# A change to a kernel

A Trainium2 kernel in raw Bass. Each change is traced through the code before it is run; then its result is given, and at the end why.

## The inputs

From the reference program:

~~~python
kernel_name = 'mk_gnn_preln_d4_gnn_r16_8eb32e'
~~~

The reference program's inputs, by name, type and shape:

~~~text
x: float32 [3125, 256]
src: int32 [103125]
dst: int32 [103125]
edge_type_64: int32 [103125]
edge_type_8: int32 [103125]
node_type_4: int32 [3125]
L0_gnn_k_linears: float32 [4, 256, 256]
L0_gnn_q_linears: float32 [4, 256, 256]
L0_gnn_v_linears: float32 [4, 256, 256]
L0_gnn_a_linears: float32 [4, 256, 256]
L0_gnn_relation_att: float32 [8, 4, 64, 64]
L0_gnn_relation_msg: float32 [8, 4, 64, 64]
L0_gnn_relation_pri: float32 [8, 4]
L0_gnn_skip: float32 [4]
L1_gnn_weight: float32 [256, 256]
L1_gnn_attn_l: float32 [4, 64]
L1_gnn_attn_r: float32 [4, 64]
L2_gnn_W_gc: float32 [256, 256]
L2_gnn_b_gc: float32 [256]
L2_gnn_W_res: float32 [256, 256]
L2_gnn_b_res: float32 [256]
L2_gnn_Wg: float32 [256, 64]
L2_gnn_bg: float32 [64]
L2_gnn_w1: float32 [64, 256, 512]
L2_gnn_b1: float32 [64, 512]
L2_gnn_w2: float32 [64, 512, 256]
L2_gnn_b2: float32 [64, 256]
L2_gnn_gamma: float32 [256]
L2_gnn_beta: float32 [256]
L3_gnn_query_emb: float32 [256]
L3_gnn_Wq: float32 [256, 256]
L3_gnn_bq: float32 [256]
L3_gnn_Wk: float32 [256, 256]
L3_gnn_bk: float32 [256]
L3_gnn_Wv: float32 [256, 256]
L3_gnn_bv: float32 [256]
L3_gnn_rel_w: float32 [64, 64]
L3_gnn_Wo: float32 [256, 256]
L3_gnn_bo: float32 [256]
L3_gnn_gamma: float32 [256]
L3_gnn_beta: float32 [256]
~~~

## The kernel

This version passes the check below. Parts that the changes do not touch are left out, as marked.

~~~python
import concourse.bass as bass
from concourse import mybir
from contextlib import ExitStack, contextmanager
F32, BF16, I32, U32 = mybir.dt.float32, mybir.dt.bfloat16, mybir.dt.int32, mybir.dt.uint32
ALU, ACT, AX = mybir.AluOpType, mybir.ActivationFunctionType, mybir.AxisListType
P = 128
N, E, D = 3125, 103125, 256
H, DK = 4, 64
NT, R8, R64 = 4, 8, 64
NB = -(-N // P)
NBP = NB + 1
NP = NBP * P
# ... lines 13 to 26 left out
EX, HID, CAP = 64, 512, 1024
NTILE = N * 2 // P + EX
SLOTS = NTILE * P
# ... lines 30 to 55 left out
def rows(t, start, count=P):
    return t[bass.ds(start, count), :]
def at_least(eng, sem, count):
    if not isinstance(count, int) or count > 0:
# ... lines 60 to 64 left out
def run_ahead(eng, times, body):
    body(0, True)
    with eng.Fori(1, times - 1) as i:
        body(snap(eng, i + 0), True)
    body(times - 1, False)
def snap(eng, v):
    return v if isinstance(v, int) else eng.snap(v)
# ... lines 72 to 91 left out
def layer0_nodes(nc, A, T, K):
    with Stage(nc, "l0n") as S:
# ... lines 94 to 159 left out
        w_in, ra_in, rk_ps, rk_done = S.sem("w_in"), S.sem("ra_in"), S.sem("rk_ps"), S.sem("rk_done")
# ... lines 161 to 178 left out
        def _(sp):
# ... lines 180 to 198 left out
            for w, a in ((wq, "q"), (wk, "k"), (wv, "v")):
                sp.dma_start(w[:, :, :, :].rearrange("p t c n -> p (t c) n"),
                             A[f"L0_gnn_{a}_linears"].rearrange("t (c p) n -> p (t c) n", p=P)).then_inc(w_in, 16)
# ... lines 202 to 205 left out
            def load(i):
                for u in range(2):
                    at_least(sp, x_used[u], i)
                    r = snap(sp, (2 * i + u) * P)
                    sp.dma_start(x[:, u, :], rows(T["x0"], r)).then_inc(x_in[u], 16)
                    sp.dma_start(mk[:, u, :], rows(T["tmask"], r)).then_inc(x_in[u], 16)
            def step(i, more):
                n = snap(sp, i + 1)
                if more:
                    load(n)
                for u in range(2):
                    r = snap(sp, (2 * i + u) * P)
# ... lines 218 to 220 left out
                    sp.dma_start(rows(T["q0"], r), q3[:, u, :, :].rearrange("p j n -> p (j n)")).then_inc(tab_out[u], 16)
                    sp.dma_start(rows(T["table0"].rearrange("(n r) c -> n (r c)", r=R8), r),
# ... lines 223 to 227 left out
            sp.dma_start(T["xslot"][0:SLOTS, :].rearrange("(b p) n -> p b n", p=P), zero[:, :].unsqueeze(1).to_broadcast([P, NTILE, D])).then_inc(stored, 16)
# ... lines 229 to 232 left out
            with sp.Fori(2, STEPS - 1) as i:
                step(snap(sp, i + 0), True)
# ... lines 235 to 240 left out
        def _(pool):
# ... lines 242 to 267 left out
            for i in range(NI):
                e0 = pool.value_load(K["items"][0:1, 0, i:i + 1], min_val=0, max_val=E)
                pool.dma_start(K["recs"][:, i, :, :].rearrange("p g c -> p (g c)"),
                               T["rec"][bass.ds(e0, EW), :].rearrange("(p g) c -> p (g c)", g=G)).then_inc(recs_in, 16)
            pool.wait_ge(recs_in, 16 * (NI + 1))
        @block.vector
        def _(dve):
# ... lines 275 to 376 left out
            def onehots(k):
                at_least(dve, oh_used, k)
                c0 = snap(dve, k * (HS * HG))
                for c in range(HS):
                    for out, w, v in ((ohl, P, lof), (ohh, NBP, hif)):
                        last = dve.tensor_tensor(out[c].rearrange("p (g k) -> p g k", g=HG), K["iota"][0:EC, 0:w].unsqueeze(1).to_broadcast([EC, HG, w]),
                                                 v[:, bass.ds(c0 + c * HG, HG)].unsqueeze(2).to_broadcast([EC, HG, w]), ALU.is_equal)
                last.then_inc(oh_built, 1)
            def masked(i):
                for u in range(2):
                    dve.wait_ge(x_in[u], snap(dve, (i + 1) * 32))
                    normalise(nc, dve, x[:, u, :], st[:, u, :], mv[:, u, :], h[:, u, :], var_ready[u], root_ready[u], snap(dve, i + 1))
# ... lines 389 to 393 left out
            def step(i, more):
                n = snap(dve, i + 1)
                if more:
                    masked(n)
                for u in range(2):
                    at_least(dve, tab_out[u], snap(dve, i * 32))
# ... lines 400 to 414 left out
            with dve.Fori(FIRST, STEPS - 1) as i:
                step(snap(dve, i + 0), True)
                onehots(snap(dve, i - (FIRST - 1)))
# ... lines 418 to 423 left out
        def _(pe):
# ... lines 425 to 430 left out
            pe.wait_ge(w_in, 48)
            pe.wait_ge(rk_done, 2)
            def turn_rows(i):
                for u in range(2):
                    pe.wait_ge(hm_ready[u], snap(pe, i + 1))
                    at_least(pe, hT_ready, snap(pe, 2 * i + u))
# ... lines 437 to 439 left out
            def step(i, more):
                n = snap(pe, i + 1)
                pe.wait_ge(hT_ready, snap(pe, 2 * i + 2))
# ... lines 443 to 454 left out
                for u in range(2):
                    for c in range(8):
                        k, j, hh = c // 4, c // 2 % 2, c % 2
                        at_least(pe, big_out, snap(pe, i * 16 + (u * 8 + c - 1)))
# ... lines 459 to 472 left out
            def degrees(k):
                pe.wait_ge(oh_built, snap(pe, k + 1))
# ... lines 475 to 486 left out
            with pe.Fori(FIRST, STEPS - 1) as i:
                step(snap(pe, i + 0), True)
                degrees(snap(pe, i - FIRST))
# ... lines 490 to 493 left out
        def _(act):
            def roots(i):
                for u in range(2):
                    root(nc, act, mv[:, u, :], K["eps"], var_ready[u], root_ready[u], snap(act, i + 1))
            def turned(i):
                for u in range(2):
                    act.wait_ge(t_ps[u], snap(act, i + 1))
                    act.activation(hT[:, :, u, :], pT[:, :, :], ACT.Copy).then_inc(hT_ready, 1)
            def step(i, more):
                n = snap(act, i + 1)
# ... lines 504 to 512 left out
                for u in range(2):
                    at_least(act, tab_out[u], snap(act, i * 32))
                    for c in range(8):
                        k, hd = c // 4, c % 4
                        act.wait_ge(big_ps, snap(act, i * 16 + (u * 8 + c + 1)))
                        act.activation(tab[:, u, :, k, hd * DK:(hd + 1) * DK], pB[c % 2][:, :, :], ACT.Copy).then_inc(big_out, 1)
                    act.wait_ge(big_out, snap(act, i * 16 + (u * 8 + 8)))
# ... lines 520 to 528 left out
def attention_items(nc, name, table, ridx, q, agg, T, K, rel=None):
    with Stage(nc, name) as S:
# ... lines 531 to 588 left out
        def live(m):
            return 0 <= m < NBT
        @block.sync
        def _(sp):
# ... lines 593 to 610 left out
            def load_queries(n):
                b0 = sp.value_load(K["items"][0:1, 1, n:n + 1], min_val=0, max_val=NB * P)
                if n >= QS:
                    sp.wait_ge(qe_ps, n - QS + 1)
                sp.dma_start(qb[:, n % QS, :, :].rearrange("p j n -> p (j n)"), q[bass.ds(b0, P), :]).then_inc(q_in[n % QS], 16)
            def store(n):
                b0 = sp.value_load(K["items"][0:1, 1, n:n + 1], min_val=0, max_val=NB * P)
                ends = sp.value_load(K["items"][0:1, 5, n:n + 1], min_val=0, max_val=1)
                sp.wait_ge(item_done, n + 1)
                sp.dma_start(agg[bass.ds(b0, P), :], acc[:, n % BI, :, :].rearrange("p h c -> p (h c)"), cond=ends).then_inc(stored[n % BI], 16)
            load_rows(0)
            load_queries(0)
            if first:
                for h in range(H):
                    sp.dma_start(K["pen"][bass.ds(h, BI * G, H), :, 1:P + 1], T["drow"].rearrange("(m k) p -> k m p", k=BI * G)).then_inc(pen_in, 16)
# ... lines 626 to 636 left out
        def _(pool):
# ... lines 638 to 647 left out
            for n in range(NI):
# ... lines 649 to 651 left out
                for g in range(G):
                    pool.indirect_dma_start(kv[:, n % SK, g, :], None, table[:, :],
                                            bass.IndirectOffsetOnAxis(ap=K["recs"][:, n, g, ridx:ridx + 1], axis=0)).then_inc(kv_ready[n % SK], 16)
        @block.vector
        def _(dve):
# ... lines 657 to 755 left out
            for t in range(-BI, NI + BI):
# ... lines 757 to 765 left out
                if live(m) and j == 1:
# ... lines 767 to 770 left out
                if live(m) and j == 1:
# ... lines 772 to 775 left out
                if live(m) and j == 0:
                    run_max(m)
                if live(m) and j == 1:
# ... lines 779 to 781 left out
                if live(m) and j == 0:
                    run_ends(m)
                if live(m) and j == 1:
# ... lines 785 to 795 left out
        def _(pe):
# ... lines 797 to 864 left out
            for t in range(-BI, NI + BI):
                m, j = divmod(t, BI)
                n = t + BI
                if live(m) and j == 0:
                    turn_scores(m)
                if live(m) and j == 1:
# ... lines 871 to 873 left out
                if live(m) and j == 0:
# ... lines 875 to 879 left out
        def _(act):
# ... lines 881 to 917 left out
            for t in range(0, NI + 1):
                m, j = divmod(t, BI)
                y = t - 1
                if live(m) and j == 1:
# ... lines 922 to 925 left out
                if live(m) and j == 0:
# ... lines 927 to 929 left out
def layer12_nodes(nc, A, T, K, M):
    WX = D + 2 * H
    with Stage(nc, "l12n") as S:
# ... lines 933 to 978 left out
        def _(sp):
# ... lines 980 to 985 left out
            for t in range(NBP):
                sp.wait_ge(tb_ready, t + 1)
                sp.dma_start(rows(T["table1"], t * P), tb[:, t % TB, :]).then_inc(tb_out[t % TB], 16)
                sp.dma_start(rows(T["tablel"], t * P), tb[:, t % TB, D:D + H]).then_inc(tb_out[t % TB], 16)
# ... lines 990 to 998 left out
        def _(pool):
# ... lines 1000 to 1002 left out
            for t in range(NBP):
                j = t // GW
                pool.indirect_dma_start(gd[:, t, :], None, T["table1"][:, :], bass.IndirectOffsetOnAxis(ap=di[:, t:t + 1], axis=0)).then_inc(g_in[j], 16)
                pool.indirect_dma_start(gs[:, t, :], None, T["tablel"][:, :], bass.IndirectOffsetOnAxis(ap=si[:, t:t + 1], axis=0)).then_inc(g_in[j], 16)
# ... lines 1007 to 1203 left out
def sum_items(nc, name, table, A, T, K, M):
    with Stage(nc, name) as S:
# ... lines 1206 to 1220 left out
        def _(pool):
# ... lines 1222 to 1225 left out
            for i in range(NI):
# ... lines 1227 to 1229 left out
                for g in range(G):
                    pool.indirect_dma_start(row[:, s, g, 0:D], None, table[:, :],
                                            bass.IndirectOffsetOnAxis(ap=idx[:, i, g:g + 1], axis=0)).then_inc(row_ready[s], 16)
# ... lines 1233 to 1274 left out
        def _(act):
            for i in range(NI):
                s, n = turn(i)
                b = act.value_load(K["items"][0:1, 2, i:i + 1], min_val=0, max_val=NB)
# ... lines 1279 to 1281 left out
                last = act.activation(all_agg[:, bass.ds(b, 1), :].rearrange("p b c -> p (b c)"), acc[:, s, :], ACT.Copy)
                last.then_inc(filed[s], 1)
        @block.sync
        def _(sp):
# ... lines 1286 to 1290 left out
            sp.dma_start(M["bg"][:, :], A["L2_gnn_bg"].rearrange("(o n) -> o n", o=1).to_broadcast([P, EX])).then_inc(next_in, 16)
            sp.wait_ge(next_in, 16 * 6)
def route(nc, A, T, K, M):
    with Stage(nc, "gate") as S:
# ... lines 1295 to 1299 left out
        lg = S.sb("lg", [P, NBP, EX])
        v8 = S.sb("v8", [P, NBP, 8])
        i8 = S.sb("i8", [P, NBP, 8], U32)
        live = S.sb("live", [P, NBP])
# ... lines 1304 to 1307 left out
        oh = S.sb("oh", [P, 2, EX, NBP], BF16)
        picked = S.sb("picked", [P, EX, NBP])
        again = S.sb("again", [P, EX, NBP])
        upto = S.sb("upto", [P, EX, NBP], BF16)
        before = S.sb("before", [P, P], BF16)
        ones = S.sb("ones", [P, P], BF16)
        ps = S.sb("ps", [P, EX, NBP])
        pr = S.sb("pr", [P, 2, EX, NBP])
# ... lines 1316 to 1322 left out
        to = S.sb("to", [P, NBP, 2], I32)
        cc = S.sb("cc", [EX, 1])
        s8 = S.sb("s8", [EX, CAP // P])
        nt = S.sb("nt", [EX, 1])
        ts = S.sb("ts", [EX, 2])
        dg = S.sb("dg", [EX, EX])
        ji = S.sb("ji", [EX, NTILE], I32)
        jf = S.sb("jf", [EX, NTILE])
        s8i = S.sb("s8i", [EX, CAP // P], I32)
        sr = S.sb("sr", [P, EX])
        tf = S.sb("tf", [1, 2, NTILE])
        EB = EX // 4
# ... lines 1335 to 1347 left out
        def _(pool):
# ... lines 1349 to 1351 left out
            pool.iota(ji[:, :], pattern=[[1, NTILE]], base=0, channel_multiplier=0)
# ... lines 1353 to 1358 left out
            for t in range(NBP):
                for k in range(2):
                    pool.indirect_dma_start(T["xslot"][:, :], bass.IndirectOffsetOnAxis(ap=to[:, t, k:k + 1], axis=0), xx[:, t, :], None).then_inc(sent, 16)
            pool.wait_ge(sent, 16 * 2 * NBP)
        @block.vector
        def _(dve):
            dve.tensor_scalar(rd[:, :], agg[:, :, D], 1.0, None, ALU.max).then_inc(clipped, 1)
            dve.tensor_tensor(bias[:, 0, :], bias[:, 0, :], bias[:, 1, :], ALU.add)
            dve.tensor_reduce(live[:, :], K["mask"][:, :, 0, :], AX.X, ALU.add)
# ... lines 1368 to 1378 left out
            def logits(t):
                dve.wait_ge(l_ps, t + 1)
                dve.tensor_tensor(lg[:, t, :], pL[t % 2][:, 0:EX], bg[:, :], ALU.add).then_inc(lg_ready, 1)
# ... lines 1382 to 1399 left out
            alive = live[:, :].unsqueeze(2).to_broadcast([P, NBP, 2])
# ... lines 1401 to 1404 left out
            for k in range(2):
                last = dve.tensor_tensor(oh[:, k, :, :], K["iota"][:, 0:EX].unsqueeze(2).to_broadcast([P, EX, NBP]),
                                         ef[:, :, k].unsqueeze(1).to_broadcast([P, EX, NBP]), ALU.is_equal)
# ... lines 1408 to 1418 left out
            dve.tensor_scalar(cc[:, :], pCount[0:EX, 0:1], float(CAP), None, ALU.min)
# ... lines 1420 to 1423 left out
            dve.tensor_copy(ts[:, 0:1], pFirst[0:EX, 0:1])
            dve.drain()
            dve.tensor_tensor(ts[:, 1:2], ts[:, 0:1], nt[:, :], ALU.add)
            dve.tensor_scalar(dg[:, :], K["ident"][0:EX, 0:EX], ts[:, 0:1], float(FAR), ALU.mult, ALU.mult)
# ... lines 1428 to 1431 left out
            dve.tensor_copy(sr[:, :], pBase[:, 0:EX])
            dve.tensor_scalar(tf[:, 0, :], pTiles[0:1, 0:NTILE], float(EX - 1), None, ALU.min)
            dve.tensor_scalar(tf[:, 1, :], pTiles[0:1, 0:NTILE], float(EX), None, ALU.is_lt)
            dve.drain()
            dve.tensor_copy(K["tiles"][:, :, :], tf[:, :, :])
# ... lines 1437 to 1442 left out
            dve.tensor_tensor(pr[:, :, :, :], oh[:, :, :, :], ps[:, :, :].unsqueeze(1).to_broadcast([P, 2, EX, NBP]), ALU.mult)
# ... lines 1444 to 1476 left out
        @block.scalar
        def _(act):
            act.wait_ge(clipped, 1)
            act.activation(rd[:, :], rd[:, :], ACT.Sqrt).then_inc(rooted, 1)
            def turned(t):
                act.wait_ge(t_ps, t + 1)
                if t >= 2:
                    act.wait_ge(xx_ps, t - 1)
                act.activation(mT[:, t % 2, :, :].rearrange("p c k -> p (c k)"), pT[t % 2][:, :], ACT.Copy).then_inc(mT_ready, 1)
            def turned_xx(t):
                act.wait_ge(t2_ps, t + 1)
                if t >= 2:
                    act.wait_ge(l_ps, t - 1)
                act.activation(xT[:, t % 2, :, :].rearrange("p c k -> p (c k)"), pT2[t % 2][:, 0:2 * P], ACT.Copy).then_inc(xT_ready, 1)
            for t in range(NBP + 2):
                if t < NBP:
                    turned(t)
                if 0 <= t - 2 < NBP:
                    turned_xx(t - 2)
            act.wait_ge(dv_ready, 1)
            act.activation(ev[:, :], dv[:, :], ACT.Exp).then_inc(ev_ready, 1)
        @block.tensor
        def _(pe):
            def turn(t):
                pe.wait_ge(mh_ready, t + 1)
                if t >= 2:
                    pe.wait_ge(mT_ready, t - 1)
                for c in range(4):
                    x = mh[:, t % 2, c * P:(c + 1) * P] if c < 2 else h2[:, t, (c - 2) * P:(c - 1) * P]
                    last = pe.transpose(pT[t % 2][:, c * P:(c + 1) * P], x, K["ident"][:, :])
                last.then_inc(t_ps, 1)
            def residual(t):
                pe.wait_ge(mT_ready, t + 1)
                if t >= 2:
                    pe.wait_ge(xx_ready, t - 1)
                for c in range(4):
                    last = pe.matmul(pXX[t % 2][:, 0:D], mT[:, t % 2, c, :], w[:, c, :], start=(c == 0), stop=(c == 3))
                last.then_inc(xx_ps, 1)
            def turn_xx(t):
                pe.wait_ge(xx_ready, t + 1)
                if t >= 2:
                    pe.wait_ge(xT_ready, t - 1)
                for c in range(2):
                    last = pe.transpose(pT2[t % 2][:, c * P:(c + 1) * P], xx[:, t, c * P:(c + 1) * P], K["ident"][:, :])
                last.then_inc(t2_ps, 1)
            def logits(t):
                pe.wait_ge(xT_ready, t + 1)
                if t >= 2:
                    pe.wait_ge(lg_ready, t - 1)
                for c in range(2):
                    last = pe.matmul(pL[t % 2][:, 0:EX], xT[:, t % 2, c, :], wg[:, c, :], start=(c == 0), stop=(c == 1))
                last.then_inc(l_ps, 1)
            for t in range(NBP + 3):
                if t < NBP:
                    turn(t)
                if 0 <= t - 1 < NBP:
                    residual(t - 1)
                if 0 <= t - 2 < NBP:
                    turn_xx(t - 2)
                if 0 <= t - 3 < NBP:
                    logits(t - 3)
            pe.wait_ge(bf_ready, 1)
            pe.wait_ge(consts, 1)
            pe.wait_ge(upto_ready, 1)
            pe.matmul(pCount[0:EX, 0:1], upto[:, :, NBP - 1], ones[:, 0:1], start=True, stop=True).then_inc(count_ps, 1)
            flat = lambda a: a.rearrange("p e t -> p (e t)")
            pe.wait_ge(lg_ready, NBP)
            for b in range(4):
                out = wide[:, b, 0:EB * NBP]
                e = slice(b * EB, (b + 1) * EB)
                pe.matmul(out, before[:, :], flat(oh[:, 0, e, :]), start=True, stop=False)
                pe.matmul(out, before[:, :], flat(oh[:, 1, e, :]), start=False, stop=False)
                last = pe.matmul(out, ones[:, :], flat(upto[:, e, :]), start=False, stop=True)
            last.then_inc(rank_ps, 1)
            pe.wait_ge(nt_ready, 1)
            pe.matmul(pFirst[0:EX, 0:1], K["upper"][0:EX, 0:EX], nt[:, :], start=True, stop=True).then_inc(first_ps, 1)
            pe.wait_ge(dg_ready, 1)
            pe.matmul(pBase[:, 0:EX], K["ones"][0:EX, :], dg[:, :], start=True, stop=True)
            pe.matmul(pTiles[0:1, 0:NTILE], K["ones"][0:EX, 0:1], jf[:, :], start=True, stop=True).then_inc(base_ps, 1)
def experts(nc, A, T, K):
# ... lines 1557 to 1562 stand in the diff
        b2 = S.sb("b2", [P, U, D])
        x = S.sb("x", [P, U, D])
        xT = S.sb("xT", [P, U, 2, P])
        b1T = S.sb("b1T", [P, U, HC])
        h1 = S.sb("h1", [P, U, HC, P])
        y = S.sb("y", [P, U, D])
        zero = S.sb("zero", [P, D])
        pX = [S.ps(f"pX{u}", [P, 4, P]) for u in range(2)]
        pH = [S.ps(f"pH{u}", [P, HC, P]) for u in range(2)]
        pY = [S.ps(f"pY{u}", [P, 512]) for u in range(2)]
        w_in, stored = S.sems_of("w_in", U), S.sems_of("stored", U)
        x_ps, xT_ready, h_ps, h_ready, y_ps, y_ready = (S.sem(k) for k in ("x_ps", "xT_ready", "h_ps", "h_ready", "y_ps", "y_ready"))
        turn, zeroed, dump = S.sem("turn"), S.sem("zeroed"), S.sem("dump")
        block = S.block()
        def need(eng, sem, i, u):
            at_least(eng, sem, snap(eng, i * U + (u + 1)))
        @block.sync
        def _(sp):
# ... lines 1581 to 1600 stand in the diff
                    if not (isinstance(i, int) and i == NTILE // U - 1):
                        load(i + 1, u)
            step(0)
            with sp.Fori(1, NTILE // U - 1) as i:
                step(i)
            step(NTILE // U - 1)
            sp.wait_ge(dump, 16)
            for u in range(U):
                sp.wait_ge(stored[u], 16 * (NTILE // U))
        @block.gpsimd
        def _(pool):
            pool.memset(zero[:, :], 0.0).then_inc(zeroed, 1)
        @block.tensor
        def _(pe):
            def turn_rows(i, u):
                pe.wait_ge(w_in[u], snap(pe, (i + 1) * 80))
                need(pe, xT_ready, *((i, u - 2) if u >= 2 else (i - 1, u + U - 2)))
                for c in range(2):
                    pe.transpose(pX[u % 2][:, c, :], x[:, u, bass.ds(c, P, 2)], K["ident"][:, :])
                pe.transpose(pX[u % 2][:, 2, 0:HC], b1[:, u, :], K["ident"][0:HC, 0:HC]).then_inc(x_ps, 1)
            def hidden(i, u):
                need(pe, xT_ready, i, u)
                need(pe, h_ready, *((i, u - 2) if u >= 2 else (i - 1, u + U - 2)))
                for m in range(HC):
                    for c in range(2):
                        last = pe.matmul(pH[u % 2][:, m, :], w1[:, u, c, m * P:(m + 1) * P], xT[:, u, c, :], start=(c == 0), stop=(c == 1))
                last.then_inc(h_ps, 1)
            def result(i, u):
                need(pe, h_ready, i, u)
                need(pe, y_ready, *((i, u - 2) if u >= 2 else (i - 1, u + U - 2)))
                for m in range(HC):
                    last = pe.matmul(pY[u % 2][:, 0:D], h1[:, u, m, :], w2[:, u, m, :], start=(m == 0), stop=(m == HC - 1))
                last.then_inc(y_ps, 1)
            def step(i):
                turn_rows(i, 0)
                for u in range(U):
                    if u + 1 < U:
                        turn_rows(i, u + 1)
                    hidden(i, u)
                    if u > 0:
                        result(i, u - 1)
                result(i, U - 1)
            repeat(pe, NTILE // U, step)
        @block.scalar
        def _(act):
            def step(i):
                for u in range(U):
                    need(act, h_ps, i, u)
                    need(act, xT_ready, i, u)
                    need(act, y_ps, i - 1, u)
                    for m in range(HC):
                        last = act.activation(h1[:, u, m, :], pH[u % 2][:, m, :], ACT.Gelu, bias=b1T[:, u, m:m + 1])
                    last.then_inc(h_ready, 1)
            repeat(act, NTILE // U, step)
        @block.vector
        def _(dve):
            def turned(i, u):
                need(dve, x_ps, i, u)
                need(dve, h_ready, i - 1, u)
                dve.tensor_copy(b1T[:, u, :], pX[u % 2][:, 2, 0:HC])
                dve.tensor_copy(xT[:, u, :, :], pX[u % 2][:, 0:2, :]).then_inc(xT_ready, 1)
            def result(i, u):
                at_least(dve, stored[u], snap(dve, i * 16))
                need(dve, y_ps, i, u)
                dve.tensor_tensor(y[:, u, :], pY[u % 2][:, 0:D], b2[:, u, :], ALU.add).then_inc(y_ready, 1)
            def step(i):
                turned(i, 0)
                for u in range(U):
                    if u + 1 < U:
                        turned(i, u + 1)
                    if u > 0:
                        result(i, u - 1)
                result(i, U - 1)
            repeat(dve, NTILE // U, step)
def combine(nc, A, T, K, M):
    with Stage(nc, "comb") as S:
        U = 4
        QB = (7, 7, 6, 6)
        Q0 = (0, 7, 14, 20)
        xx = M["xx"]
# ... lines 1681 to 1712 left out
        def _(pool):
            for t in range(NBP):
                if t >= U:
                    pool.wait_ge(y_done, t - U + 1)
                for k in range(2):
                    pool.indirect_dma_start(ya[:, t % U, k, :], None, T["yslot"][:, :], bass.IndirectOffsetOnAxis(ap=K["slot"][:, t, k:k + 1], axis=0)).then_inc(y_in[t % U], 16)
# ... lines 1719 to 1786 left out
def layer3_nodes(nc, A, T, K, M):
    with Stage(nc, "l3n") as S:
# ... lines 1789 to 1820 left out
        def _(sp):
# ... lines 1822 to 1824 left out
            for t in range(NBP):
                sp.wait_ge(kv_ready, t + 1)
                sp.dma_start(rows(T["table3"], t * P), kv[:, t % R, :, :].rearrange("p k n -> p (k n)")).then_inc(kv_out[t % R], 16)
                sp.wait_ge(q_split, t + 1)
                sp.dma_start(rows(T["q3"], t * P), q3[:, t % R, :, :].rearrange("p j n -> p (j n)")).then_inc(q_out[t % R], 16)
# ... lines 1830 to 1963 left out
def output(nc, A, T, K, out):
    with Stage(nc, "fin") as S:
# ... lines 1966 to 1983 left out
        w_in, gb_in = S.sem("w_in"), S.sem("gb_in")
# ... lines 1985 to 2069 left out
        def _(pe):
# ... lines 2071 to 2087 left out
            pe.wait_ge(w_in, 32)
# ... lines 2089 to 2095 left out
        def _(act):
            act.dma_start(w[:, :, :], A["L3_gnn_Wo"].rearrange("(c p) n -> p c n", p=P)).then_inc(w_in, 16)
            act.dma_start(bo[:, :], A["L3_gnn_bo"].rearrange("(o n) -> o n", o=1)).then_inc(w_in, 16)
# ... lines 2099 to 2111 left out
SCRATCH = {"x0": ([NP, D], F32), "rec": ([EP, 4], I32), "tmask": ([NP, 2 * NT], F32), "itemf": ([NI, 4], F32),
# ... lines 2113 to 2115 left out
           "xslot": ([SLOTS + 2 * NBP * P, D], F32), "yslot": ([SLOTS + P, D], F32), "x3": ([NP, D], F32), "h3": ([NP, D], F32),
           "q3": ([NP, 3 * D], BF16), "table3": ([NP, 2 * D], F32), "rel": ([R64, 3 * DK], BF16), "drow": ([NI * G, P], BF16), "erow": ([NI * G, P], BF16), "agg3": ([NP, H * HV], F32)}
DEBUG = False
def build(nc, A, out):
    ctx = ExitStack()
    with ctx:
        T = {k: nc.dram_tensor(f"t_{k}", s, d, **({"kind": "ExternalOutput"} if DEBUG else {})).ap() for k, (s, d) in SCRATCH.items()}
        sb = lambda name, shape, dt=F32: ctx.enter_context(nc.sbuf_tensor(f"k_{name}", shape, dt))
        K = {"ident": sb("ident", [P, P]), "ones": sb("ones", [P, P]), "upper": sb("upper", [P, P]), "iota": sb("iota", [P, P]),
# ... lines 2125 to 2130 left out
             "slot": sb("slot", [P, NBP, 2], I32), "share": sb("share", [P, NBP, 2]), "tiles": sb("tiles", [1, 2, NTILE], I32)}
# ... lines 2132 to 2134 left out
        with ExitStack() as held:
            on = lambda name, shape: held.enter_context(nc.sbuf_tensor(f"moe_{name}", shape, F32))
            M = {"xx": on("xx", [P, NBP, D])}
            with ExitStack() as front:
                on = lambda name, shape: front.enter_context(nc.sbuf_tensor(f"moe_{name}", shape, F32))
                M |= {"agg": on("agg", [P, NBP, D + 1]), "h2": on("h2", [P, NBP, D]), "w": on("w", [P, 4, D]),
                      "wg": on("wg", [P, 2, EX]), "bias": on("bias", [P, 2, D]), "bg": on("bg", [P, EX])}
# ... lines 2142 to 2166 left out
~~~

## The check

Each version is built for the chip and then run in the instruction-level simulator with its race detector on. The run must end, and the outputs must be finite and agree with the reference within bounds. A version can fail by a data race, a semaphore race, a deadlock, NaN or inf, wrong values, a read of memory that it has not written, or a refusal by the build. The simulator fills memory that was never written with NaN and refuses most reads of bytes that still belong to an earlier tile. The race detector takes semaphore waits and drains, with what follows from them, as order. Queue order serves between TensorE's matmuls and transposes, except in the row-tile case below; on another engine it does not order a compute instruction's write after an earlier compute instruction's read, whatever the distance. It also counts as data races, when nothing orders them, two engines on one PSUM bank and 32-partition quadrant, reads included; two matmuls from different row tiles of one tiling mode into one bank and quadrant; and two Pool instructions in which different Q7 cores both read or both write the same 16 partitions, the cores being counted from each operand's start partition. A wait on an engine's compute instruction covers its earlier compute instructions. Most reads of SBUF or PSUM bytes last written under another tensor's name are refused, padding included.

## Change 1, to the kernel above

~~~diff
--- before.py
+++ after.py
@@ -1557,6 +1557,7 @@
     with Stage(nc, "exp") as S:
         HC = HID // P
         U = 8
+        TURNS = NTILE // U
         w1 = S.sb("w1", [P, U, 2, HID])
         w2 = S.sb("w2", [P, U, HC, D])
         b1 = S.sb("b1", [HC, U, P])
@@ -1581,20 +1582,20 @@
             sp.wait_ge(zeroed, 1)
             sp.dma_start(T["yslot"][SLOTS:SLOTS + P, :], zero[:, :]).then_inc(dump, 16)
             def load(i, u):
-                e = sp.value_load(K["tiles"][0:1, 0, bass.ds(i * U + u, 1)], min_val=0, max_val=EX - 1)
-                live = sp.value_load(K["tiles"][0:1, 1, bass.ds(i * U + u, 1)], min_val=0, max_val=1)
+                e = sp.value_load(K["tiles"][0:1, 0, bass.ds(i + u * TURNS, 1)], min_val=0, max_val=EX - 1)
+                live = sp.value_load(K["tiles"][0:1, 1, bass.ds(i + u * TURNS, 1)], min_val=0, max_val=1)
                 need(sp, y_ready, i - 1, u)
                 sp.sem_inc(turn, 1)
-                sp.dma_start(w1[:, u, :, :], A["L2_gnn_w1"][bass.ds(e, 1), :, :].rearrange("e (p c) n -> p (e c) n", c=2), cond=live).then_inc(w_in[u], 16)
-                sp.dma_start(w2[:, u, :, :], A["L2_gnn_w2"][bass.ds(e, 1), :, :].rearrange("e (c p) n -> p (e c) n", p=P), cond=live).then_inc(w_in[u], 16)
-                sp.dma_start(x[:, u, :], rows(T["xslot"], snap(sp, (i * U + u) * P)), cond=live).then_inc(w_in[u], 16)
+                sp.dma_start(w1[:, u, :, :], A["L2_gnn_w1"][bass.ds(e, 1), :, :].rearrange("e (p c) n -> p (e c) n", c=2), **({} if isinstance(i, int) and i == 0 else {"cond": live})).then_inc(w_in[u], 16)
+                sp.dma_start(w2[:, u, :, :], A["L2_gnn_w2"][bass.ds(e, 1), :, :].rearrange("e (c p) n -> p (e c) n", p=P), **({} if isinstance(i, int) and i == 0 else {"cond": live})).then_inc(w_in[u], 16)
+                sp.dma_start(x[:, u, :], rows(T["xslot"], snap(sp, (i + u * TURNS) * P)), **({} if isinstance(i, int) and i == 0 else {"cond": live})).then_inc(w_in[u], 16)
                 sp.dma_start(b1[:, u, :], A["L2_gnn_b1"][bass.ds(e, 1), :].rearrange("e (m p) -> (e m) p", p=P)).then_inc(w_in[u], 16)
-                sp.dma_start(b2[:, u, :], A["L2_gnn_b2"][bass.ds(e, 1), :].to_broadcast([P, D]), cond=live).then_inc(w_in[u], 16)
+                sp.dma_start(b2[:, u, :], A["L2_gnn_b2"][bass.ds(e, 1), :].to_broadcast([P, D]), **({} if isinstance(i, int) and i == 0 else {"cond": live})).then_inc(w_in[u], 16)
             for u in range(U):
                 load(0, u)
             def step(i):
                 for u in range(U):
-                    r = snap(sp, (i * U + u) * P)
+                    r = snap(sp, (i + u * TURNS) * P)
                     need(sp, y_ready, i, u)
                     sp.sem_inc(turn, 1)
                     sp.dma_start(rows(T["yslot"], r), y[:, u, :]).then_inc(stored[u], 16)
~~~

### Trace

1. The diff in order.
 - `TURNS = NTILE // U` adds a Python integer and no buffer.
 - In `load`, both `value_load` calls index `K["tiles"]` with `i + u * TURNS` instead of `i * U + u`.
 - The loads of `w1`, `w2`, `x` and `b2` drop `cond=live` when `i` is the Python integer 0. They keep it otherwise.
 - The `x` load reads `xslot` rows from `(i + u * TURNS) * P`.
 - `b1` is unchanged and still has no condition.
 - In `step`, the `yslot` row `r` takes the same new index.
 - Semaphores `w_in`, `y_ready`, `stored`, `turn` and the slots numbered by `u` are untouched.

2. Does the new index cover every tile exactly once? N*2 = 6250, and 6250 // 128 = 48, so NTILE = 48 + 64 = 112, SLOTS = 14336 and TURNS = 14. Slot u=0 takes tiles 0 to 13, u=1 takes 14 to 27, and u=7 takes 98 to 111. Since 8 * 14 = 112 there is no remainder. First trip i=0 gives 0, 14, 28, 42, 56, 70, 84, 98. Middle trip i=6 gives 6, 20, ..., 104. Last trip i=13 gives 13, 27, ..., 111. The mapping is one to one.

3. Does any access run out of bounds? `sp.Fori(1, NTILE // U - 1)` runs i = 1..12, and its `load(i + 1, u)` reaches turn 13. The largest tile index is 13 + 98 = 111, inside `tiles` of width 112. The largest row start is 111 * 128 = 14208, and 14208 + 128 = 14336 = SLOTS. Both `xslot` and `yslot` hold at least that. The final integer call `step(13)` issues no load, by `i == NTILE // U - 1`.

4. Do loads and stores still speak of the same tile? During `step(i)`, slot u stores `y[:, u]` to row (i + 14u) * 128. The data came from `load(i, u)`, which read tile i + 14u for the expert, `x` and both biases. The other engines use only `u` for buffers and `i` for counts. `need` still waits for i * 8 + u + 1, which counts processed pieces rather than tile numbers. For i=1, u=3 the store waits for `y_ready` >= 12, and that piece is number 12 in issue order. The count is right although the tile is 43.

5. Why might the first turn matter? Tiles are packed live first, since `ts` holds each expert's first tile and its end. About 6250 rows over 64 experts occupy at least 49 tiles and at most 112. Under the new mapping the first turn includes tile 98, and perhaps 70 and 84, which can be dead. With `cond=live` a skipped load would leave `w1`, `w2`, `x` and `b2` of that slot unwritten, and PE would read NaN. The changed lines issue these four loads without a condition for integer 0. `for u in range(U): load(0, u)` passes exactly that integer, so all eight slots are filled before any use.

6. Are the bytes loaded for a dead tile finite? The expert is `tf[:, 0, :]`, held to EX - 1 = 63 by `ALU.min`, so weights and biases come from a real expert. Flag 1 is the comparison with 64. The `x` rows of tile 98 start at 12544. The layer 0 DMA writes `T["xslot"][0:SLOTS, :]` with `zero`, all NTILE blocks, so those rows hold zeros rather than unwritten memory. The wait on that DMA is in omitted lines, but it is one DMA over live and dead tiles alike, and padding rows of live tiles already rely on it. The scatter in `route` ends with `pool.wait_ge(sent, 16 * 2 * NBP)`. The fresh reads need no other producer.

7. What happens at later dead turns? `load(1, u)` from `step(0)` has i = 1, so the condition returns. Inside Fori, `isinstance(i, int)` is false and short-circuits, which also gives `cond`. A dead tile reuses the slot's last weights and rows. For u=5, with tile 70 live and tile 80 dead, the leftovers are finite. For u=7, the turn 0 load supplies finite leftovers even if all fourteen tiles are dead. `b1` is refreshed from expert 63 and is also finite. A live tile reloads all four buffers under the same flag, so it never mixes old weights with new rows.

8. Can these dead results reach an output? They go to the dead tile's own `yslot` rows. Combine gathers through `K["slot"]`, whose real entries belong to live tiles because `live` and the expert bases come from the same table. The rows are finite in any case. The dump block at SLOTS is written separately and its address is unchanged. No live row is overwritten, by the one-to-one map of step 2.

9. Do semaphore counts change? PE waits for `(i + 1) * 80`, five DMAs of 16. Five increments remain at every turn, conditional or not. Turn 0 therefore gives 80, turn 6 gives 560 and turn 13 gives 1120. A conditional DMA's completion counting is used at later turns as before, and removing the condition at turn 0 can only make it an ordinary DMA. `stored[u]` is still met at 16 * 14 = 224.

10. Could an unconditional write race? At turn 0 the slots have no earlier reader in this stage. Slot reuse at turn 1 waits on `need(sp, y_ready, i, u)` in `step` and again in `load`. `y_ready` follows `y_ps`, which follows the PE reads of weights and activations. The add itself reads `b2` and carries the increment. Stores of `y` are guarded by `at_least(dve, stored[u], i * 16)`. The two DRAM row ranges are disjoint across pieces, so no store order is needed.

11. Does the builder meet a new kind of operand? `i + u * TURNS` is a register expression plus a constant, simpler than the former product. The row start is still snapped, and the keyword expansion yields either no keyword or the same `cond`. At turn 0 `live` is loaded and unused, which is harmless. Shapes, dtypes and the HWDGE queue are unchanged. SBUF grows by nothing.

12. Weighing: no fault was found. The riskiest access is the first PE read of a slot whose turn 0 tile is dead, such as tile 98. It is closed by the unconditional turn 0 loads together with the zeroing of `xslot[0:SLOTS]`. The forecast is that the version passes.

Verdict before the run: it passes the check (chance of passing: 90 in 100).

### Result

The version passed the check.

## Why change 1 passed

A near version read memory that it had not written, or went out of bounds:

~~~text
RuntimeError: Attempt to read data for sbuf tensor exp_w1 (id: 173) accessed memory that's potentially conflicting with
  - moe_h2 (line 2140, 
~~~

From that version to this one:

~~~diff
--- before.py
+++ after.py
@@ -1587,9 +1587,9 @@
                 need(sp, y_ready, i - 1, u)
                 sp.sem_inc(turn, 1)
-                sp.dma_start(w1[:, u, :, :], A["L2_gnn_w1"][bass.ds(e, 1), :, :].rearrange("e (p c) n -> p (e c) n", c=2), cond=live).then_inc(w_in[u], 16)
-                sp.dma_start(w2[:, u, :, :], A["L2_gnn_w2"][bass.ds(e, 1), :, :].rearrange("e (c p) n -> p (e c) n", p=P), cond=live).then_inc(w_in[u], 16)
-                sp.dma_start(x[:, u, :], rows(T["xslot"], snap(sp, (i + u * TURNS) * P)), cond=live).then_inc(w_in[u], 16)
+                sp.dma_start(w1[:, u, :, :], A["L2_gnn_w1"][bass.ds(e, 1), :, :].rearrange("e (p c) n -> p (e c) n", c=2), **({} if isinstance(i, int) and i == 0 else {"cond": live})).then_inc(w_in[u], 16)
+                sp.dma_start(w2[:, u, :, :], A["L2_gnn_w2"][bass.ds(e, 1), :, :].rearrange("e (c p) n -> p (e c) n", p=P), **({} if isinstance(i, int) and i == 0 else {"cond": live})).then_inc(w_in[u], 16)
+                sp.dma_start(x[:, u, :], rows(T["xslot"], snap(sp, (i + u * TURNS) * P)), **({} if isinstance(i, int) and i == 0 else {"cond": live})).then_inc(w_in[u], 16)
                 sp.dma_start(b1[:, u, :], A["L2_gnn_b1"][bass.ds(e, 1), :].rearrange("e (m p) -> (e m) p", p=P)).then_inc(w_in[u], 16)
-                sp.dma_start(b2[:, u, :], A["L2_gnn_b2"][bass.ds(e, 1), :].to_broadcast([P, D]), cond=live).then_inc(w_in[u], 16)
+                sp.dma_start(b2[:, u, :], A["L2_gnn_b2"][bass.ds(e, 1), :].to_broadcast([P, D]), **({} if isinstance(i, int) and i == 0 else {"cond": live})).then_inc(w_in[u], 16)
             for u in range(U):
                 load(0, u)
~~~

The riskiest place is the first read of each slot. With `i + u * TURNS` and TURNS = 14, turn 0 takes tiles 0, 14, ..., 98. The old index `i * U + u` took tiles 0 to 7, at the packed front, and the kernel before the change passed with its conditional loads.

The near version has the new index but keeps `cond=live` at turn 0. If a slot's first tile is dead, the DMAs of `w1`, `w2`, `x` and `b2` are skipped, while `w_in[u]` must still reach 80. PE then reads `w1` bytes still held under the name `moe_h2`, a tensor of the earlier stage. The message names `exp_w1` and `moe_h2`; that the reader is the matmul in `hidden` is likely, and the tile is not named.

Here `{} if isinstance(i, int) and i == 0` makes these loads unconditional for all eight slots, as `load(0, u)` passes the integer 0. Later dead tiles reuse finite bytes of the same names. The expert is clamped by `float(EX - 1), None, ALU.min`, and `T["xslot"][0:SLOTS, :]` is zeroed, so a dead tile's load reads written rows. The deciding rule, that most reads of bytes last written under another tensor's name are refused, comes from the check and the message.

On a chip. No chip run of this version is shown, and a pass in the simulator leaves that open.

The trace in hindsight. Step 5 decided it: dead first tiles, and the unconditional `load(0, u)` that fills every slot.

Step 5 has two false phrases. "PE would read NaN": the near version was refused for `exp_w1` bytes conflicting with `moe_h2`. "at least 49 tiles": that holds only without clipping. `float(CAP), None, ALU.min` limits an expert to 1024 rows, 8 tiles, so two full experts could leave 16 live tiles. The upper figure, 112, recounts correctly.

Step 6 rested partly on a left-out wait after the zeroing, and step 8 on left-out lines that form `K["slot"]`. For this input, the pass settles both doubts in the simulator, along with the conditional counting of step 9; other routings are not run.

To carry over. When a change reassigns work to buffer slots whose loads are conditional, check that every slot is written under its own name before its first read, as by a load without a condition or surely live, because most reads of bytes left by an earlier tensor are refused.
